# A change to a kernel

A Trainium2 kernel in Tile for eight cores. Each change is traced through the code before it is run; then its result is given, and at the end why.

## The reference

~~~python
import numpy as np
import jax
import jax.numpy as jnp
def _softmax(x, axis=-1):
    return jax.nn.softmax(x, axis=axis)
def _gelu(x):
    return jax.nn.gelu(x, approximate=True)
def _silu(x):
    return jax.nn.silu(x)
def _sigmoid(x):
    return jax.nn.sigmoid(x)
def _layernorm(x, axis=-1, eps=1e-05):
    m = jnp.mean(x, axis=axis, keepdims=True)
    v = jnp.var(x, axis=axis, keepdims=True)
    return (x - m) / jnp.sqrt(v + eps)
def _scatter_add(tgt, idx, src, axis=0):
    return tgt.at[idx].add(src)
def _segment_sum(src, seg, n):
    return jax.ops.segment_sum(src, seg, n)
kernel_name = 'mk_macaron_d1_jaxref_r8_fc11b5'
def setup_float32(seed: int=0):
    np.random.seed(seed)
    _w = jnp.asarray
    def _L0_attn_setup():
        import math
        import jax, jax.numpy as jnp
        import numpy as np
        EMBED_DIM = 128
        NUM_HEADS = 16
        HEAD_DIM = EMBED_DIM // NUM_HEADS
        def _xavier(key, fan_in, fan_out):
            lim = math.sqrt(6.0 / (fan_in + fan_out))
            return jax.random.uniform(key, (fan_out, fan_in), jnp.float32, -lim, lim)
        key = jax.random.key(0)
        kx, kq, kk, kv, ko = jax.random.split(key, 5)
        B, L = (4, 256)
        x = jax.random.normal(kx, (B, L, EMBED_DIM), jnp.float32)
        return {'x': x, 'wq': _xavier(kq, EMBED_DIM, EMBED_DIM), 'bq': jnp.zeros((EMBED_DIM,), jnp.float32), 'wk': _xavier(kk, EMBED_DIM, EMBED_DIM), 'bk': jnp.zeros((EMBED_DIM,), jnp.float32), 'wv': _xavier(kv, EMBED_DIM, EMBED_DIM), 'bv': jnp.zeros((EMBED_DIM,), jnp.float32), 'wo': _xavier(ko, EMBED_DIM, EMBED_DIM), 'bo': jnp.zeros((EMBED_DIM,), jnp.float32)}
    _L0_attn_in = _L0_attn_setup()
    def _L0_ffn_setup():
        import jax, jax.numpy as jnp
        import numpy as np
        EMB = 128
        FF = 4 * EMB
        def _ternary(w):
            scale = jnp.maximum(jnp.mean(jnp.abs(w)), 1e-08)
            w_t = jnp.clip(jnp.round(w / scale), -1.0, 1.0)
            return w + jax.lax.stop_gradient(w_t - w)
        key = jax.random.key(0)
        kx, k1, k2, kb1, kb2 = jax.random.split(key, 5)
        x = jax.random.normal(kx, (4, 256, EMB), dtype=jnp.float32)
        lim1 = 1.0 / np.sqrt(EMB)
        lim2 = 1.0 / np.sqrt(FF)
        W1 = jax.random.uniform(k1, (FF, EMB), jnp.float32, -lim1, lim1)
        b1 = jax.random.uniform(kb1, (FF,), jnp.float32, -lim1, lim1)
        W2 = jax.random.uniform(k2, (EMB, FF), jnp.float32, -lim2, lim2)
        b2 = jax.random.uniform(kb2, (EMB,), jnp.float32, -lim2, lim2)
        return {'x': x, 'W1': W1, 'b1': b1, 'W2': W2, 'b2': b2}
    _L0_ffn_in = _L0_ffn_setup()
    _d = {'L0_attn_x': _L0_attn_in['x'], 'L0_attn_wq': _L0_attn_in['wq'], 'L0_attn_bq': _L0_attn_in['bq'], 'L0_attn_wk': _L0_attn_in['wk'], 'L0_attn_bk': _L0_attn_in['bk'], 'L0_attn_wv': _L0_attn_in['wv'], 'L0_attn_bv': _L0_attn_in['bv'], 'L0_attn_wo': _L0_attn_in['wo'], 'L0_attn_bo': _L0_attn_in['bo'], 'L0_ffn_W1': _L0_ffn_in['W1'], 'L0_ffn_b1': _L0_ffn_in['b1'], 'L0_ffn_W2': _L0_ffn_in['W2'], 'L0_ffn_b2': _L0_ffn_in['b2']}
    _x0 = _d['L0_attn_x']
    _d['L0_attn_x'] = jax.random.normal(jax.random.fold_in(jax.random.key(0), 1), (16, 512, 128), dtype=_x0.dtype)
    del _x0
    return _d
def reference_float32(L0_attn_x, L0_attn_wq, L0_attn_bq, L0_attn_wk, L0_attn_bk, L0_attn_wv, L0_attn_bv, L0_attn_wo, L0_attn_bo, L0_ffn_W1, L0_ffn_b1, L0_ffn_W2, L0_ffn_b2):
    def _L0_attn_ref(x, wq, bq, wk, bk, wv, bv, wo, bo):
        import math
        import jax, jax.numpy as jnp
        import numpy as np
        EMBED_DIM = 128
        NUM_HEADS = 16
        HEAD_DIM = EMBED_DIM // NUM_HEADS
        def _xavier(key, fan_in, fan_out):
            lim = math.sqrt(6.0 / (fan_in + fan_out))
            return jax.random.uniform(key, (fan_out, fan_in), jnp.float32, -lim, lim)
        B, L, D = x.shape
        H, Dh = (NUM_HEADS, HEAD_DIM)
        def proj(w, b):
            return (jnp.einsum('bld,ed->ble', x, w) + b).reshape(B, L, H, Dh).transpose(0, 2, 1, 3)
        q, k, v = (proj(wq, bq), proj(wk, bk), proj(wv, bv))
        scale = 1.0 / math.sqrt(H)
        scores = jnp.einsum('bhqd,bhkd->bhqk', q, k) * scale
        attn = jax.nn.softmax(scores, axis=-1)
        out = jnp.einsum('bhqk,bhkd->bhqd', attn, v)
        out = out.transpose(0, 2, 1, 3).reshape(B, L, D)
        return jnp.einsum('bld,ed->ble', out, wo) + bo
    def _L0_ffn_ref(x, W1, b1, W2, b2):
        import jax, jax.numpy as jnp
        import numpy as np
        EMB = 128
        FF = 4 * EMB
        def _ternary(w):
            scale = jnp.maximum(jnp.mean(jnp.abs(w)), 1e-08)
            w_t = jnp.clip(jnp.round(w / scale), -1.0, 1.0)
            return w + jax.lax.stop_gradient(w_t - w)
        h = jnp.einsum('bsd,fd->bsf', x, _ternary(W1)) + b1
        h = jax.nn.gelu(h, approximate=False)
        out = jnp.einsum('bsf,df->bsd', h, _ternary(W2)) + b2
        return out
    x = L0_attn_x
    x = x + 0.5 * _L0_ffn_ref(_layernorm(x, axis=-1), L0_ffn_W1, L0_ffn_b1, L0_ffn_W2, L0_ffn_b2)
    x = x + _L0_attn_ref(_layernorm(x, axis=-1), L0_attn_wq, L0_attn_bq, L0_attn_wk, L0_attn_bk, L0_attn_wv, L0_attn_bv, L0_attn_wo, L0_attn_bo)
    x = x + 0.5 * _L0_ffn_ref(_layernorm(x, axis=-1), L0_ffn_W1, L0_ffn_b1, L0_ffn_W2, L0_ffn_b2)
    return x
_drawn_inputs = setup_float32
def setup_float32(seed=0):
    import zlib
    import numpy as np
    out = dict(_drawn_inputs(seed))
    spreads = {'L0_attn_bq': (0.0, 0.8),
     'L0_attn_bk': (0.0, 2.0),
     'L0_attn_bv': (0.0, 0.8),
     'L0_attn_bo': (0.0, 2.0)}
    factors = {'L0_attn_wq': 8.0,
     'L0_attn_wk': 8.0,
     'L0_attn_wv': 8.0,
     'L0_attn_wo': 8.0,
     'L0_ffn_b1': 8.0,
     'L0_ffn_b2': 64.0}
    for name, (base, spread) in spreads.items():
        noise = np.random.default_rng([zlib.crc32(name.encode()), seed]).standard_normal(out[name].shape)
        drawn = base * np.exp(spread * noise) if base else spread * noise
        out[name] = jnp.asarray(drawn.astype(out[name].dtype))
    for name, factor in factors.items():
        out[name] = (out[name] * factor).astype(out[name].dtype)
    return out
def setup_inputs():
    return {k: jnp.asarray(v).astype(jnp.bfloat16) for k, v in setup_float32(0).items()}
def reference(**inputs):
    out = reference_float32(**{k: v.astype(jnp.float32) for k, v in inputs.items()})
    return jax.tree.map(lambda v: v.astype(jnp.bfloat16), out)
~~~

## The kernel

This version passes the check below.

~~~python
import concourse.bass as bass
import concourse.tile as tile
from concourse import mybir
from concourse.masks import make_identity
F32 = mybir.dt.float32
F16 = mybir.dt.float16
U32 = mybir.dt.uint32
I32 = mybir.dt.int32
U16 = mybir.dt.uint16
BF16 = mybir.dt.bfloat16
ALU = mybir.AluOpType
ACT = mybir.ActivationFunctionType
AX = mybir.AxisListType
MS = 64.0
SHIFT = 60.0
ZMAX = 1e33
def input_shard_spec():
    return {"L0_attn_x": (("core_a", "core_b", "hbm"), None, None)}
def kernel(tc, ins, outs):
    nc = tc.nc
    x, out = ins["L0_attn_x"], outs[0]
    NB = x.shape[0]
    E = mybir.EngineType
    with (
        tc.tile_pool(name="const", bufs=1) as cp,
        tc.tile_pool(name="work", bufs=2) as wp,
        tc.tile_pool(name="pp", bufs=7) as pp,
        tc.tile_pool(name="psS", bufs=2, space=bass.MemoryType.PSUM) as psS,
        tc.tile_pool(name="psM", bufs=3, space=bass.MemoryType.PSUM) as psM,
        tc.manual_schedule(engines={E.PE, E.Activation, E.DVE, E.Pool}),
    ):
        xin = [cp.tile([128, 4, 128], BF16, name=f"xin{b}") for b in range(NB)]
        xv = [x[b].rearrange("(p c) d -> p c d", c=4) for b in range(NB)]
        w1 = cp.tile([128, 4, 128], BF16, name="w1")
        w2 = cp.tile([128, 512], BF16, name="w2")
        wl = {n: cp.tile([128, 128], BF16, name=n) for n in ("wq", "wk", "wv", "wo")}
        b1b = cp.tile([128, 4], BF16, name="b1b")
        b2b = cp.tile([128, 128], BF16, name="b2b")
        bob = cp.tile([128, 128], BF16, name="bob")
        brow = cp.tile([1, 1, 128], BF16, name="brow")
        bvc = cp.tile([128, 1], BF16, name="bvc")
        nc.scalar.dma_start(out=w1[:], in_=ins["L0_ffn_W1"].rearrange("(p c) d -> p c d", c=4))
        nc.sync.dma_start(out=xin[0][:], in_=xv[0])
        nc.sync.dma_start(out=w2[:], in_=ins["L0_ffn_W2"][:, :])
        nc.scalar.preload_act_table_set("gelu_and_others")
        nc.scalar.dma_start(out=xin[1][:], in_=xv[1])
        nc.sync.dma_start(out=b1b[:], in_=ins["L0_ffn_b1"].rearrange("(p c) -> p c", c=4))
        nc.sync.dma_start(out=b2b[:], in_=ins["L0_ffn_b2"][:].partition_broadcast(128))
        for n in ("wk", "wq", "wv", "wo"):
            nc.sync.dma_start(out=wl[n][:], in_=ins["L0_attn_" + n][:, :])
        nc.sync.dma_start(out=brow[:, 0, :], in_=ins["L0_attn_bq"].rearrange("(o e) -> o e", o=1))
        nc.sync.dma_start(out=bvc[:], in_=ins["L0_attn_bv"].rearrange("(e o) -> e o", o=1))
        nc.sync.dma_start(out=bob[:], in_=ins["L0_attn_bo"][:].partition_broadcast(128))
        idb = cp.tile([128, 128], BF16, name="idb")
        make_identity(nc, idb[:])
        nhalf = cp.tile([128, 4], F32, name="nhalf")
        nc.gpsimd.memset(nhalf[:], -0.5)
        wqk = cp.tile([128, 2, 2, 8, 16], BF16, name="wqk")
        nc.vector.memset(wqk[:].rearrange("p a g j i -> p (a g j i)").bitcast(U32), 0)
        nmax = []
        for i in range(2):
            t = cp.tile([128, 2, 16, 16], BF16, name=f"nmax{i}")
            nc.vector.memset(t[:].rearrange("p a h i -> p (a h i)").bitcast(U32), 0)
            nmax.append(t)
        onesf = cp.tile([128, 128], F32, name="onesf")
        nc.vector.memset(onesf[:], 1.0 / 65536.0)
        c256 = cp.tile([128, 128], BF16, name="c256")
        nc.vector.memset(c256[:], 1.0 / 256.0)
        c128 = cp.tile([128, 128], BF16, name="c128")
        nc.vector.memset(c128[:], 1.0 / 128.0)
        browp = cp.tile([1, 3, 16, 16], F16, name="browp")
        nc.vector.memset(browp[:].rearrange("p a h i -> p (a h i)").bitcast(U32), 0)
        idh = cp.tile([128, 128], F16, name="idh")
        nc.gpsimd.tensor_copy(out=idh[:], in_=idb[:])
        vx = cp.tile([128, NB * 16, 4, 9], F16, name="vx")
        nc.gpsimd.memset(vx[:, :, :, 8:9], 1.0)
        kt = []
        for b in range(NB):
            t = cp.tile([128, 4, 16, 16], F16, name=f"kt{b}")
            nc.gpsimd.memset(t[:].rearrange("p c h i -> p (c h i)").bitcast(U32), 0)
            kt.append(t)
        negm = cp.tile([128, 1], F16, name="negm")
        nc.gpsimd.memset(negm[:], -1.0 / 512.0)
        def stats(st, xs, c):
            nc.vector.bn_stats(out=st[:, c, :], in_=xs[:, c, :])
        def rstd(mv, st, rs, c0, n):
            for c in range(c0, c0 + n):
                nc.vector.bn_aggr(out=mv[:, c, :], in_=st[:, c, :])
            nc.gpsimd.tensor_scalar(out=rs[:, c0 : c0 + n], in0=mv[:, c0 : c0 + n, 1], scalar1=1.0, scalar2=1e-5, op0=ALU.mult, op1=ALU.add)
            nc.gpsimd.tensor_tensor(out=rs[:, c0 : c0 + n], in0=rs[:, c0 : c0 + n], in1=nhalf[:, :n], op=ALU.pow)
        def ln_tiles(n, tag):
            return [wp.tile([128, n, k] if k else [128, n], F32, tag=f"{tag}{nm}", name=nm) for nm, k in (("st", 6), ("mv", 2), ("rs", 0))]
        def ln_stats(xs, n, tag):
            st, mv, rs = ln_tiles(n, tag)
            for c0 in range(0, n, 2):
                stats(st, xs, c0)
                stats(st, xs, c0 + 1)
                rstd(mv, st, rs, c0, 2)
            return mv, rs
        def normalize(xs, n, tag, mv, rs, eng):
            xn = wp.tile([128, n, 128], F16, tag=tag + "xn", name="xn")
            for c in range(n):
                eng.tensor_scalar(out=xn[:, c, :], in0=xs[:, c, :], scalar1=mv[:, c, 0:1], scalar2=rs[:, c : c + 1],
                                  op0=ALU.subtract, op1=ALU.mult)
            return xn
        def turn(xn, n):
            ptt = psM.tile([128, n, 128], F16, tag="A", name="ptt")
            for c in range(n):
                nc.tensor.transpose(ptt[:, c, :], xn[:, c, :], idh[:])
            return ptt
        def ln_apply(xs, n, tag, mv, rs, xT=None):
            ptt = turn(normalize(xs, n, tag, mv, rs, nc.vector), n)
            if xT is None:
                xT = cp.tile([128, n, 128], F16, name=tag + "xT")
            nc.vector.tensor_copy(out=xT[:], in_=ptt[:])
            return xT
        def hidden(xT, n, tag):
            hs = wp.tile([128, 4, n, 128], F16, tag=tag + "h", name="hs")
            per = 8 // n
            for cc in range(4 // per if per < 4 else 1):
                ph = psS.tile([128, per if per < 4 else 4, n * 128], F32, tag="S", name="ph")
                k = min(per, 4)
                for i in range(k):
                    nc.tensor.matmul(out=ph[:, i, :], lhsT=w1T[:, cc * k + i, :], rhs=xT.rearrange("p n t -> p (n t)"), start=True, stop=True)
                for i in range(k):
                    c = cc * k + i
                    nc.scalar.activation(out=hs[:, c].rearrange("p n t -> p (n t)"), in_=ph[:, i, :], func=ACT.Gelu, bias=b1f[:, c : c + 1])
            return hs
        def project_out(hs, n, py, resid):
            nc.tensor.matmul(out=py[:], lhsT=c256[:], rhs=b2b[:].unsqueeze(1).to_broadcast([128, n, 128]), start=True, stop=False)
            if resid is not None:
                nc.tensor.matmul(out=py[:], lhsT=idb[:], rhs=resid, start=False, stop=False)
            for c in range(4):
                for t in range(n):
                    nc.tensor.matmul(out=py[:, t, :], lhsT=hs[:, c, t, :], rhs=w2T[:, c, :], start=False, stop=(c == 3 and t == n - 1))
        wsum = cp.tile([128, 2], F32, name="wsum")
        thr = cp.tile([128, 2], F32, name="thr")
        nthr = cp.tile([128, 2], F32, name="nthr")
        def tern_sum(w, i, name):
            junk = cp.tile([128, 512], BF16, name=name + "j")
            nc.scalar.activation(out=junk[:], in_=w, func=ACT.Abs, accum_out=wsum[:, i : i + 1])
            pm = psM.tile([128, 512], F32, tag="A", name="pm")
            nc.tensor.matmul(out=pm[:, 0:1], lhsT=onesf[:], rhs=wsum[:, i : i + 1], start=True, stop=True)
            return pm
        def tern_cut(w, i, val, name, pm):
            nc.vector.tensor_scalar(out=thr[:, i : i + 1], in0=pm[:, 0:1], scalar1=1e-8, scalar2=0.5, op0=ALU.max, op1=ALU.mult)
            nc.vector.tensor_scalar(out=nthr[:, i : i + 1], in0=thr[:, i : i + 1], scalar1=-1.0, scalar2=None, op0=ALU.mult)
            pos = cp.tile([128, 512], BF16, name=name + "p")
            nc.vector.tensor_scalar(out=pos[:], in0=w, scalar1=thr[:, i : i + 1], scalar2=val, op0=ALU.is_gt, op1=ALU.mult)
            neg = cp.tile([128, 512], BF16, name=name + "n")
            nc.vector.tensor_scalar(out=neg[:], in0=w, scalar1=nthr[:, i : i + 1], scalar2=val, op0=ALU.is_lt, op1=ALU.mult)
            t = cp.tile([128, 512], BF16, name=name + "t")
            nc.vector.tensor_tensor(out=t[:], in0=pos[:], in1=neg[:], op=ALU.subtract)
            return t
        w1f = w1[:].rearrange("p c d -> p (c d)")
        mv0, rs0 = ln_stats(xin[0], 4, "l10")
        pm1 = tern_sum(w1f, 0, "t1")
        pm2 = tern_sum(w2[:], 1, "t2")
        st1, mv1, rs1 = ln_tiles(4, "l11")
        for c in range(4):
            stats(st1, xin[1], c)
        t1 = tern_cut(w1f, 0, 1.0, "t1", pm1)
        w1T = cp.tile([128, 4, 128], F16, name="w1T")
        pt = psM.tile([128, 4, 128], BF16, tag="A", name="pt1")
        for c in range(4):
            nc.tensor.transpose(pt[:, c, :], t1[:, c * 128 : (c + 1) * 128], idb[:])
        nc.scalar.copy(out=w1T[:], in_=pt[:])
        b1f = cp.tile([128, 4], F32, name="b1f")
        nc.gpsimd.tensor_copy(out=b1f[:], in_=b1b[:])
        xn0 = normalize(xin[0], 4, "l10", mv0, rs0, nc.vector)
        ptt = turn(xn0, 4)
        rstd(mv1, st1, rs1, 0, 4)
        xT1 = [cp.tile([128, 4, 128], F16, name=f"l1{b}xT") for b in range(NB)]
        nc.vector.tensor_copy(out=xT1[0][:], in_=ptt[:])
        hs0 = hidden(xT1[0][:], 4, "f")
        t2 = tern_cut(w2[:], 1, 0.5, "t2", pm2)
        xn1 = normalize(xin[1], 4, "l11", mv1, rs1, nc.vector)
        w2T = cp.tile([128, 4, 128], F16, name="w2T")
        pt = psM.tile([128, 4, 128], BF16, tag="A", name="pt2")
        t2v = t2[:].rearrange("d (p c) -> d c p", c=4)
        for c in range(4):
            nc.tensor.transpose(pt[:, c, :], t2v[:, c, :], idb[:])
        nc.vector.tensor_copy(out=w2T[:], in_=pt[:])
        pt = psM.tile([128, 4, 128], BF16, tag="A", name="pt3")
        for i, n in enumerate(("wq", "wk", "wv", "wo")):
            nc.tensor.transpose(pt[:, i, :], wl[n][:], idb[:])
        for i in range(2):
            nc.vector.tensor_scalar(
                out=wqk[:, i, :, :, 0:8],
                in0=pt[:, i, :].rearrange("p (g j i) -> p g j i", g=2, j=8),
                scalar1=0.25 if i == 0 else 1.0, scalar2=None, op0=ALU.mult,
            )
        wkvo = cp.tile([128, 3, 128], BF16, name="wkvo")
        nc.vector.tensor_copy(out=wkvo[:], in_=pt[:, 1:4, :])
        ptt = turn(xn1, 4)
        nc.vector.tensor_copy(out=xT1[1][:], in_=ptt[:])
        ids = cp.tile([128, 128], BF16, name="ids")
        nc.gpsimd.tensor_scalar(out=ids[:], in0=idb[:], scalar1=1.0 / MS, scalar2=0.0, op0=ALU.mult, op1=ALU.add)
        one1 = cp.tile([1, 1], F16, name="one1")
        nc.gpsimd.memset(one1[:], 1.0)
        nc.gpsimd.tensor_scalar(out=browp[:, 0, :, 0:8], in0=brow[:, 0, :].rearrange("p (h i) -> p h i", h=16),
                                scalar1=0.25, scalar2=0.0, op0=ALU.mult, op1=ALU.add)
        nc.gpsimd.memset(browp[:, 1, :, 8:9], MS)
        nc.gpsimd.memset(browp[:, 2, :, 8:9], -SHIFT / MS)
        pb = psM.tile([128, 512], F32, tag="A", name="pb")
        for i in range(3):
            for g in range(2):
                nc.tensor.matmul(out=pb[:, i * 2 + g : i * 2 + g + 1], lhsT=browp[:, i, g * 8 : g * 8 + 8, :].rearrange("p j i -> p (j i)"),
                                 rhs=one1[:], start=True, stop=True)
        bqk = cp.tile([128, 6], F32, name="bqk")
        nc.vector.tensor_copy(out=bqk[:], in_=pb[:, 0:6])
        mask = cp.tile([128, 8], F32, name="mask")
        nc.vector.tensor_reduce(out=mask[:], in_=idb[:].rearrange("p (j i) -> p j i", j=8), axis=AX.X, op=ALU.add)
        py0 = psM.tile([128, 4, 128], F32, tag="po", bufs=1, name="py0")
        project_out(hs0, 4, py0, xin[0][:])
        mv, rs = ln_stats(py0, 4, "l20")
        bvb = cp.tile([128, 128], BF16, name="bvb")
        nc.gpsimd.tensor_copy(out=bvb[:], in_=bvc[:].to_broadcast([128, 128]))
        hs1 = hidden(xT1[1][:], 4, "f")
        nc.scalar.preload_act_table_set("exp_and_others")
        py1 = psM.tile([128, 4, 128], F32, tag="A", name="py1")
        project_out(hs1, 4, py1, xin[1][:])
        xn = normalize(py0, 4, "l20", mv, rs, nc.vector)
        x1 = [cp.tile([128, 4, 128], F32, name=f"x1_{b}") for b in range(NB)]
        nc.scalar.copy(out=x1[0][:], in_=py0[:])
        kT = [cp.tile([128, 2, 512], F16, name=f"k{b}") for b in range(NB)]
        kBD = cp.tile([128, NB * 16, 512], F16, name="kBD")
        kS = cp.tile([128, NB * 16, 128], F16, name="kS")
        qA = cp.tile([128, NB * 2, 512], F16, name="qA")
        xTs = [cp.tile([128, 4, 128], F16, name=f"xT2{b}") for b in range(NB)]
        xTc = [cp.tile([128, 4, 128], F16, name=f"xTc{b}") for b in range(NB)]
        def center(b, xn):
            pm = psM.tile([128, 512], F32, tag="A", name="pmean")
            for c in range(4):
                nc.tensor.matmul(out=pm[:, 0:1], lhsT=xn[:, c, :], rhs=negm[:], start=(c == 0), stop=(c == 3))
            nxb = wp.tile([128, 1], F32, tag="nxb", name="nxb")
            nc.vector.tensor_copy(out=nxb[:], in_=pm[:, 0:1])
            return nxb
        def project(b, i, g, on_act):
            dst = (qA[:, 2 * b + g, :], kT[b][:, g, :])[i]
            src = (xTs, xTc)[i][b]
            pq = psM.tile([128, 512], F32, tag="A", name="pq")
            nc.tensor.matmul(out=pq[:], lhsT=wqk[:, i, g].rearrange("p j i -> p (j i)"),
                             rhs=src[:].rearrange("p n t -> p (n t)"), start=True, stop=True)
            bias = bqk[:, i * 2 + g : i * 2 + g + 1]
            if on_act:
                nc.scalar.activation(out=dst, in_=pq[:], func=ACT.Identity, bias=bias)
            else:
                nc.vector.tensor_scalar(out=dst, in0=pq[:], scalar1=bias, scalar2=None, op0=ALU.add)
        def spread(b, h, eng):
            eng.tensor_scalar(out=kBD[:, 16 * b + h, :], in0=kT[b][:, h // 8, :], scalar1=mask[:, h % 8 : h % 8 + 1], scalar2=0.0, op0=ALU.mult, op1=ALU.add)
        def key_rows(b, on_act):
            pk = psM.tile([128, 4, 128], F32, tag="A", name="pk")
            for c in range(4):
                nc.tensor.matmul(out=pk[:, c, :], lhsT=xTc[b][:, c, :], rhs=wkvo[:, 0, :], start=True, stop=True)
            sq = wp.tile([128, 4, 16, 8], F32, tag="sq", name="sq")
            src = pk[:].rearrange("p c (h i) -> p c h i", h=16)
            if on_act:
                nc.scalar.activation(out=sq[:].rearrange("p c h i -> p c (h i)"), in_=pk[:], func=ACT.Square)
                for c in range(4):
                    nc.scalar.copy(out=kt[b][:, c, :, 0:8], in_=src[:, c])
            else:
                nc.vector.tensor_copy(out=kt[b][:, :, :, 0:8], in_=src)
                nc.gpsimd.tensor_tensor(out=sq[:], in0=kt[b][:, :, :, 0:8], in1=kt[b][:, :, :, 0:8], op=ALU.mult)
            return sq
        def select(b, sq):
            k = kt[b]
            n = wp.tile([128, 4, 16], F32, tag="n", name="n")
            nc.vector.tensor_reduce(out=n[:], in_=sq[:], axis=AX.X, op=ALU.add)
            yield
            m = wp.tile([128, 2, 16], U16, tag="m", name="m")
            nc.vector.tensor_tensor(out=m[:], in0=n[:, 2:4], in1=n[:, 0:2], op=ALU.is_gt)
            n2 = wp.tile([128, 2, 16], F32, tag="n2", name="n2")
            nc.vector.tensor_tensor(out=n2[:], in0=n[:, 2:4], in1=n[:, 0:2], op=ALU.max)
            nc.vector.copy_predicated(out=k[:, 0:2, :, 0:8], mask=m[:].unsqueeze(3).to_broadcast([128, 2, 16, 8]), data=k[:, 2:4, :, 0:8])
            yield
            m2 = wp.tile([128, 16], U16, tag="m2", name="m2")
            nc.vector.tensor_tensor(out=m2[:], in0=n2[:, 1], in1=n2[:, 0], op=ALU.is_gt)
            nc.vector.copy_predicated(out=k[:, 0, :, 0:8], mask=m2[:].unsqueeze(2).to_broadcast([128, 16, 8]), data=k[:, 1, :, 0:8])
            yield
            ptt = psM.tile([128, 2, 128], F16, tag="A", name="pks")
            for g in range(2):
                nc.tensor.transpose(ptt[:, g, :], k[:, 0, 8 * g : 8 * g + 8, :].rearrange("p j i -> p (j i)"), idh[:])
            ks = wp.tile([128, 2, 128], F16, tag="ks", name="ks")
            nc.vector.tensor_copy(out=ks[:], in_=ptt[:])
            return ks
        def spread_s(b, ks, h, eng):
            eng.tensor_scalar(out=kS[:, 16 * b + h, :], in0=ks[:, h // 8, :], scalar1=mask[:, h % 8 : h % 8 + 1], scalar2=0.0, op0=ALU.mult, op1=ALU.add)
        def values(b, on_act):
            pv = psM.tile([128, 4, 128], F32, tag="A", name="pv")
            for c in range(4):
                nc.tensor.matmul(out=pv[:, c, :], lhsT=xTs[b][:, c, :], rhs=wkvo[:, 1, :], start=True, stop=True)
            for c in range(4):
                src = pv[:, c].rearrange("p (h i) -> p h i", h=16)
                dst = vx[:, 16 * b : 16 * b + 16, c, 0:8]
                if on_act:
                    nc.scalar.copy(out=dst, in_=src)
                else:
                    nc.vector.tensor_copy(out=dst, in_=src)
        units = [(b, qh) for b in range(NB) for qh in range(2)]
        LAST = units[-1]
        items = [(u, h) for u in units for h in range(16)]
        qBt, pos_, Ps = {}, {}, {}
        x2 = {u: cp.tile([128, 2, 128], F32, name=f"x2{i}") for i, u in enumerate(units)}
        xT3t = [cp.tile([128, 4, 128], F16, name=f"xT3{b}") for b in range(NB)]
        xT3 = {(b, qh): xT3t[b][:, 2 * qh : 2 * qh + 2, :] for b, qh in units}
        zmax = cp.tile([128, 4], F32, name="zmax")
        def search(u, h):
            b, qh = u
            nm = nmax[units.index(u) % 2]
            for qc in range(2):
                c = qh * 2 + qc
                pa = psM.tile([128, 4, 128], F32, tag="A", name="pa")
                nc.tensor.matmul(out=pa[:], lhsT=qA[:, 2 * b + h // 8, c * 128 : c * 128 + 128], rhs=kS[:, 16 * b + h : 16 * b + h + 4, :], start=True, stop=True)
                nc.vector.tensor_reduce(out=nm[:, qc, h : h + 4, 8], in_=pa[:], axis=AX.X, op=ALU.max, negate=True)
        def shifted(u, g, heads):
            b, qh = u
            nm = nmax[units.index(u) % 2]
            pq = psM.tile([128, 256], F32, tag="A", name="pqB")
            for qc in range(2):
                nc.tensor.matmul(out=pq[:, qc * 128 : qc * 128 + 128], lhsT=nm[:, qc, 8 * g : 8 * g + 8, :].rearrange("p j i -> p (j i)"),
                                 rhs=ids[:], start=True, stop=True)
            t = wp.tile([128, 256], F16, tag="qB", bufs=4, name="qB")
            nc.vector.scalar_tensor_tensor(out=t[:], in0=pq[:], scalar=bqk[:, 4 + g : 5 + g], in1=qA[:, 2 * b + g, qh * 256 : qh * 256 + 256],
                                           op0=ALU.add, op1=ALU.add)
            for h in heads:
                qBt[u, h] = t
        def scores(u, h):
            b, qh = u
            s = psS.tile([128, 4, 256], F32, tag="S", name="s")
            for kc in range(4):
                nc.tensor.matmul(out=s[:, kc, :], lhsT=kBD[:, 16 * b + h, kc * 128 : kc * 128 + 128], rhs=qBt[u, h][:], start=True, stop=True)
            P = pp.tile([128, 4, 256], BF16, tag="P", name="P")
            nc.scalar.activation(out=P[:], in_=s[:], func=ACT.Exp)
            Ps[u, h] = P
        def weigh(u, h):
            b, qh = u
            if h == 0:
                pos_[u] = psM.tile([128, 2, 16, 9], F32, tag="po", bufs=1, name="po")
            for qc in range(2):
                for kc in range(4):
                    nc.tensor.matmul(out=pos_[u][:, qc, h, :], lhsT=Ps[u, h][:, kc, qc * 128 : qc * 128 + 128],
                                     rhs=vx[:, 16 * b + h, kc, :], start=(kc == 0), stop=(kc == 3))
        def finish(u, po, check):
            b, qh = u
            i = units.index(u)
            rz = wp.tile([128, 2, 16], F32, tag="rz", name="rz")
            nc.vector.reciprocal(out=rz[:], in_=po[:, :, :, 8])
            on = wp.tile([128, 2, 16, 8], F16, tag="on", name="on")
            nc.vector.tensor_tensor(out=on[:], in0=po[:, :, :, 0:8], in1=rz[:].unsqueeze(3).to_broadcast([128, 2, 16, 8]), op=ALU.mult)
            if check:
                nc.vector.tensor_reduce(out=zmax[:, i : i + 1], in_=po[:, :, :, 8], axis=AX.XY, op=ALU.max)
            yield
            ptt = psM.tile([128, 2, 128], F16, tag="A", name="pot")
            for qc in range(2):
                nc.tensor.transpose(ptt[:, qc, :], on[:, qc].rearrange("p h i -> p (h i)"), idh[:])
            oT = wp.tile([128, 2, 128], F16, tag="oT", name="oT")
            nc.vector.tensor_copy(out=oT[:], in_=ptt[:])
            yield
            pz = psM.tile([128, 2, 128], F32, tag="A", name="pz")
            nc.tensor.matmul(out=pz[:], lhsT=c128[:], rhs=bob[:].unsqueeze(1).to_broadcast([128, 2, 128]), start=True, stop=False)
            nc.tensor.matmul(out=pz[:], lhsT=bvb[:], rhs=wkvo[:, 2, :].unsqueeze(1).to_broadcast([128, 2, 128]), start=False, stop=False)
            for qc in range(2):
                nc.tensor.matmul(out=pz[:, qc, :], lhsT=oT[:, qc, :], rhs=wkvo[:, 2, :], start=False, stop=(qc == 1))
            nc.vector.tensor_tensor(out=x2[u][:], in0=pz[:], in1=x1[b][:, qh * 2 : qh * 2 + 2, :], op=ALU.add)
            yield
            st, mv, rs = ln_tiles(2, "l3")
            for c in range(2):
                stats(st, x2[u], c)
            rstd(mv, st, rs, 0, 2)
            yield
            xn = normalize(x2[u], 2, "l3", mv, rs, nc.vector if u == LAST else nc.gpsimd)
            yield
            if u != LAST:
                yield
            ptt = turn(xn, 2)
            nc.vector.tensor_copy(out=xT3[u], in_=ptt[:])
        def prepare(b):
            st, mv, rs = ln_tiles(4, f"l2{b}")
            for c in range(4):
                stats(st, x1[b], c)
                yield
            rstd(mv, st, rs, 0, 4)
            yield
            xn = normalize(x1[b], 4, f"l2{b}", mv, rs, nc.gpsimd)
            yield
            yield
            yield
            ptt = turn(xn, 4)
            yield
            nxb = center(b, xn)
            nc.vector.tensor_copy(out=xTs[b][:], in_=ptt[:])
            yield
            nc.vector.tensor_scalar(out=xTc[b][:], in0=xTs[b][:], scalar1=nxb[:, 0:1], scalar2=None, op0=ALU.add)
            yield
            sq = key_rows(b, False)
            yield
            project(b, 1, 0, True)
            yield
            yield
            t = select(b, sq)
            for _ in range(3):
                next(t)
                yield
            try:
                next(t)
            except StopIteration as e:
                ks = e.value
            project(b, 0, 0, True)
            for h in range(8):
                spread_s(b, ks, h, nc.gpsimd)
            yield
            project(b, 1, 1, True)
            for h in range(8, 16):
                spread_s(b, ks, h, nc.gpsimd)
            yield
            project(b, 0, 1, True)
            yield
            for h in range(16):
                spread(b, h, nc.gpsimd)
            values(b, False)
        nm2 = cp.tile([128, 4, 8, 16], BF16, name="nm2")
        nc.gpsimd.memset(nm2[:].rearrange("p c h i -> p (c h i)").bitcast(U32), 0)
        def redo(us):
            pall = cp.tile([128, NB * 16, 4, 9], F32, name="pall")
            qs = cp.tile([128, 512], F16, name="qs")
            qc_ = cp.tile([128, 512], F16, name="qc_")
            kc_ = cp.tile([128, 512], F16, name="kc_")
            vc = cp.tile([128, 4, 9], F16, name="vc")
            mx = cp.tile([128, 4], BF16, name="mx")
            Pr = cp.tile([128, 4, 512], BF16, name="Pr")
            bs = sorted({b for b, _ in us})
            with tc.For_i(2 * bs[0], 2 * bs[-1] + 2, 1) as bg:
                nc.vector.tensor_copy(out=qc_[:], in_=qA[:, bass.ds(bg, 1), :].rearrange("p o k -> p (o k)"))
                with tc.For_i(0, 8, 1) as j:
                    nc.vector.tensor_copy(out=kc_[:], in_=kBD[:, bass.ds(bg * 8 + j, 1), :].rearrange("p o k -> p (o k)"))
                    for qc in range(4):
                        pa = psM.tile([128, 512], F32, tag="A", name="ra")
                        nc.tensor.matmul(out=pa[:], lhsT=qc_[:, qc * 128 : qc * 128 + 128], rhs=kc_[:], start=True, stop=True)
                        nc.vector.tensor_reduce(out=mx[:, qc : qc + 1], in_=pa[:], axis=AX.X, op=ALU.max, negate=True)
                    nc.vector.tensor_copy(out=nm2[:, :, bass.ds(j, 1), 8], in_=mx[:].unsqueeze(2))
                pq = psM.tile([128, 512], F32, tag="A", name="rqB")
                for qc in range(4):
                    nc.tensor.matmul(out=pq[:, qc * 128 : qc * 128 + 128], lhsT=nm2[:, qc].rearrange("p j i -> p (j i)"),
                                     rhs=ids[:], start=True, stop=True)
                nc.vector.tensor_tensor(out=qs[:], in0=pq[:], in1=qc_[:], op=ALU.add)
                with tc.For_i(0, 8, 1) as j:
                    nc.vector.tensor_copy(out=kc_[:], in_=kBD[:, bass.ds(bg * 8 + j, 1), :].rearrange("p o k -> p (o k)"))
                    nc.vector.tensor_copy(out=vc[:], in_=vx[:, bass.ds(bg * 8 + j, 1), :, :].rearrange("p o c i -> p (o c) i"))
                    for half in range(2):
                        s = psS.tile([128, 2, 512], F32, tag="S", name="rs")
                        for i in range(2):
                            kc = half * 2 + i
                            nc.tensor.matmul(out=s[:, i, :], lhsT=kc_[:, kc * 128 : kc * 128 + 128], rhs=qs[:], start=True, stop=True)
                        nc.scalar.activation(out=Pr[:, half * 2 : half * 2 + 2, :], in_=s[:], func=ACT.Exp)
                    po = psM.tile([128, 4, 9], F32, tag="A", name="rpo")
                    for qc in range(4):
                        for kc in range(4):
                            nc.tensor.matmul(out=po[:, qc, :], lhsT=Pr[:, kc, qc * 128 : qc * 128 + 128], rhs=vc[:, kc, :],
                                             start=(kc == 0), stop=(kc == 3))
                    nc.vector.tensor_copy(out=pall[:, bass.ds(bg * 8 + j, 1), :, :].rearrange("p o c i -> p (o c) i"), in_=po[:])
            for b, qh in us:
                for _ in finish((b, qh), pall[:, 16 * b : 16 * b + 16, qh * 2 : qh * 2 + 2, :].rearrange("p h c i -> p c h i"), False):
                    pass
        def flagged(i, n):
            big = wp.tile([128, n], F32, tag=f"big{i}", name="big")
            nc.vector.tensor_scalar(out=big[:], in0=zmax[:, i : i + n], scalar1=ZMAX, scalar2=None, op0=ALU.is_gt)
            pf = psM.tile([128, 512], F32, tag="A", name="pf")
            nc.tensor.matmul(out=pf[0:1, 0:n], lhsT=one_col[:], rhs=big[:], start=True, stop=True)
            flag = wp.tile([1, 1], I32, tag=f"flag{i}", name="flag")
            nc.vector.tensor_reduce(out=flag[:], in_=pf[0:1, 0:n], axis=AX.X, op=ALU.max)
            return flag
        def guard(flag, us):
            v = nc.values_load(flag[0:1, 0:1], skip_runtime_bounds_check_because="only compared with zero")
            with tc.If(v > 0, preferred_fallthrough_block=False):
                redo(us)
        one_col = cp.tile([128, 1], F32, name="one_col")
        nc.gpsimd.memset(one_col[:], 1.0)
        ptt = turn(xn, 4)
        nxb = center(0, xn)
        nc.vector.tensor_copy(out=xTs[0][:], in_=ptt[:])
        nc.vector.tensor_scalar(out=xTc[0][:], in0=xTs[0][:], scalar1=nxb[:, 0:1], scalar2=None, op0=ALU.add)
        sq = key_rows(0, True)
        project(0, 0, 0, False)
        project(0, 1, 0, True)
        sel = select(0, sq)
        next(sel)
        next(sel)
        next(sel)
        spread(0, 0, nc.vector)
        spread(0, 1, nc.vector)
        try:
            next(sel)
        except StopIteration as e:
            ks = e.value
        for h in range(8):
            spread_s(0, ks, h, nc.vector)
        plan = []
        blocks = [(units[0], range(0, 4)), (units[0], range(4, 8)), (units[0], range(8, 16))]
        blocks += [(u, range(g * 8, g * 8 + 8)) for u in units[1:] for g in range(2)]
        due = None
        for u, hs_ in blocks:
            for h in hs_[::4]:
                plan.append((search, (u, h), 4))
                if due is not None:
                    plan.append(due)
                    due = None
            due = (shifted, (u, hs_[0] // 8, hs_), 0)
        plan.append(due)
        nxt = 0
        def ahead():
            nonlocal nxt
            fn, args, n = plan.pop(0)
            fn(*args)
            nxt += n
        def target(k):
            return min(64, k + 14 if k > 3 else (8, 12, 12, 16)[k])
        ahead()
        plan.insert(0, plan.pop(1))
        ahead()
        spread(0, 2, nc.vector)
        spread(0, 3, nc.vector)
        ahead()
        project(0, 1, 1, True)
        project(0, 0, 1, False)
        for h in range(4, 8):
            spread(0, h, nc.gpsimd)
        for h in range(8, 16):
            spread_s(0, ks, h, nc.gpsimd)
        for h in range(8, 16):
            spread(0, h, nc.gpsimd)
        nc.scalar.copy(out=x1[1][:], in_=py1[:])
        background = [prepare(1)]
        late = None
        ffn2 = []
        mine = {}
        ov = out.rearrange("(r b) (p c) d -> b p r c d", b=NB, c=4)
        def send(b, c0, n, py, x2s):
            m = cp.tile([128, n, 128], BF16, name=f"mine{b}{c0}")
            for i, t in enumerate(x2s):
                nc.vector.tensor_tensor(out=m[:, 2 * i : 2 * i + 2, :], in0=py[:, 2 * i : 2 * i + 2, :], in1=t[:], op=ALU.add)
            every = cp.tile([128, 8, n * 128], BF16, name=f"every{b}{c0}")
            with tc.collective(replica_groups=[list(range(8))], shared_outs=[every[:]], sems=1) as cc:
                (recv,) = cc.sems
                cc.remote_dma_broadcast_einops(every[:], m[:].rearrange("p n d -> p (n d)"), remote_sem=recv, repeat="R p f -> S p R f")
                cc.wait_inc(recv, 16, acquire=[every[:]])
            nc.sync.dma_start(out=ov[b][:, :, c0 : c0 + n, :], in_=every[:].rearrange("p r (c d) -> p r c d", c=n))
        def second():
            flag = flagged(0, 3)
            yield
            yield
            guard(flag, units[:3])
            yield
            nc.scalar.preload_act_table_set("gelu_and_others")
            hs = hidden(xT3t[0][:], 4, "f")
            hs2 = hidden(xT3[(1, 0)], 2, "f2")
            nc.scalar.preload_act_table_set("exp_and_others")
            yield
            py = psM.tile([128, 4, 128], F32, tag="A", name="py")
            project_out(hs, 4, py, None)
            send(0, 0, 4, py, [x2[(0, 0)], x2[(0, 1)]])
            yield
            py = psM.tile([128, 2, 128], F32, tag="A", name="py")
            project_out(hs2, 2, py, None)
            send(1, 0, 2, py, [x2[(1, 0)]])
        waiting = []
        hold = 0
        for k, (u, h) in enumerate(items):
            scores(u, h)
            waiting.append((u, h))
            while plan and (nxt < target(k) or (plan[0][2] == 0 and nxt - target(k) <= 0)):
                ahead()
            if k == 1:
                values(0, True)
            if background:
                try:
                    next(background[0])
                except StopIteration:
                    background.pop(0)
            if hold:
                hold -= 1
                continue
            for _ in range(2):
                if len(waiting) > 2:
                    pu, ph = waiting.pop(0)
                    weigh(pu, ph)
                    if ph == 15:
                        t = finish(pu, pos_[pu], True)
                        next(t)
                        background.insert(0, t)
                        if pu == units[2]:
                            background.append(second())
                        hold = 2
                        break
        for pu, ph in waiting:
            weigh(pu, ph)
        for t in background:
            for _ in t:
                pass
        nc.scalar.preload_act_table_set("gelu_and_others")
        t = finish(LAST, pos_[LAST], True)
        next(t)
        flag = flagged(3, 1)
        for _ in t:
            pass
        guard(flag, [LAST])
        hs = hidden(xT3[LAST], 2, "f2")
        py = psM.tile([128, 2, 128], F32, tag="A", name="py")
        project_out(hs, 2, py, None)
        send(1, 2, 2, py, [x2[LAST]])
~~~

## The check

Each version is built for the chip and then run in the instruction-level simulator with its race detector on. The run must end, and the outputs must be finite and agree with the reference within bounds. A version can fail by a data race, a semaphore race, a deadlock, NaN or inf, wrong values, a read of memory that it has not written, or a refusal by the build. The simulator fills memory that was never written with NaN and refuses most reads of bytes that still belong to an earlier tile. Tile gives a tile its slot at its first write; tiles of one tag take their slots in the order in which the code first writes them, while other ready work may be reordered; a deadlock over slots is found when the kernel is built.

## Change 1, to the kernel above

~~~diff
--- before.py
+++ after.py
@@ -12,7 +12,7 @@
 ACT = mybir.ActivationFunctionType
 AX = mybir.AxisListType
 MS = 64.0
-SHIFT = 60.0
+SHIFT = 70.0
 ZMAX = 1e33
 def input_shard_spec():
     return {"L0_attn_x": (("core_a", "core_b", "hbm"), None, None)}
~~~

### Trace

1. The single hunk changes the Python constant `SHIFT` from 60.0 to 70.0. Its only use is `nc.gpsimd.memset(browp[:, 2, :, 8:9], -SHIFT / MS)`. The fill of `browp` plane 2, column 8 of every head therefore becomes -70/64 = -1.09375 instead of -0.9375. Tile shapes, tags, PSUM banks, semaphores and instruction counts are untouched.

2. Is the value legal and exact? `browp` is F16 and 1.09375 = 35/32, which F16 holds exactly. The memset has the same engine, operand and size as before. The matmul with `one1` (1.0) for i = 2, g = 0 and 1 writes columns 4 and 5 of `pb`, and `bqk` takes them as F32. At partition 16j + 8 they hold -1.09375, and 0 elsewhere, since the plane was zeroed first by the U32 memset over all of `browp`.

3. Where does it go? `shifted` forms `t = pq + bqk[:, 4+g] + qA`. Row 16j + 8 of `pq` is the negated estimated maximum times 1/64, through `ids`. `qA` has 0 in that row, because `browp[:, 0]` fills only 0:8 and `wqk` has zeros past 0:8. On the key side `browp[:, 1, :, 8:9] = MS`, so `kT` row 8 is 64 and `mask` keeps it in `kBD` for its own head. The product is 64·(-m/64 - 70/64) = -m - 70. The exponent becomes s - m - 70.

4. Could everything underflow? `m` is the maximum over 128 selected keys of the 512, so the true maximum is at least `m`, apart from rounding. First trip: u = (0,0), h = 0 searches heads 0 to 3 in one `pa`, reduced per head; a middle search at h = 8 uses `kS` 8 to 11; the last, u = (1,1), h = 12, uses `kS` 28 to 31. Each head gets its own maximum. With a gap of zero, the largest term is e^-70, about 4e-31. `P` is BF16, with float32's exponent range, whose normal limit is about e^-87.3. Terms down to about e^-17 of the maximum survive; 512 lost terms of 3e-8 are about 1.5e-5 of the sum.

5. Does rounding of `m` upset that margin? `nmax` is BF16: for |m| between 256 and 512 the spacing is 2 and the error at most 1. Scores of that size are plausible, with q (scaled by 0.25) near 2 and k near 8 over eight dimensions, before biases. `qB` in F16 adds at most half of 2^-7 times 64 = 0.25 for values from 8 to 16. The same error hits every key of a query and cancels in the softmax. A total of two or three leaves a cutoff of e^-14, below 1e-6 per term. This suspicion does not reach the output.

6. Does the reciprocal stay finite? Z is at least about e^-73, so `rz` is at most about e^73 (5e31), below 3.4e38. `po` times `rz` is of the size of v, so `on` in F16 holds it as before. PSUM accumulates in F32, so small numerators near 1e-31 are ordinary normals.

7. Now the upper end, and `ZMAX = 1e33` (about e^76). A larger shift makes every Z smaller by e^10. The flag now rises for a gap near 146 instead of 136. Below it Z is under 1e33, and numerators are Z times v values of some tens, finite. `rz` near 1e-33 is still normal. Individual exponentials overflow only past e^88, a gap of 158, where Z already exceeds the limit. So overflow protection gains margin rather than losing it.

8. Does the fallback depend on the constant? `redo` adds `pq` and `qc_` without `bqk[:, 4+g]`, and takes the exact maximum over all 512 keys from `kBD`. `qc_` row 8 is 0, so the 64 in the key row contributes nothing to the search. It carries no `SHIFT`, and its sums normalise by themselves in `finish(..., False)`.

9. Ordering: the memset, its reader matmul and `bqk` copy are the same instructions with the same dependencies, and no wait or slot moves.

10. Weighing: the softmax is invariant to the constant, and both ends keep wide float32 room. The riskiest effect is the low end of `P`, closed by `P = pp.tile([128, 4, 256], BF16, ...)` with its e^-87 range against e^-70. The forecast is a pass.

Verdict before the run: it passes the check (chance of passing: 96 in 100).

### Result

The version passed the check.

## Why change 1 passed

A near version produced NaN or inf:

~~~text
concourse.bass_interp.WorkerFailure: Worker process crashed during simulation: 1 (exit code 1), 2 (exit code 1), 3 (exit code 1), 4 (exit code 1), 5 (exit code 1), 6 (exit code 1), 7 (exit code 1), 8 (exit code 1)
Worker 1 raised bass_rust.NonfiniteError: dt.float32@s_499_set:[[1024, 128], [1, 1024]]_acted has 401 nonfinite elements, 0.305938720703125%
(The other workers' errors are in this exception's `raised`, and on stderr.)
~~~

From that version to this one:

~~~diff
--- before.py
+++ after.py
@@ -13,5 +13,5 @@
 AX = mybir.AxisListType
 MS = 64.0
-SHIFT = -90.0
+SHIFT = 70.0
 ZMAX = 1e33
 def input_shard_spec():
~~~

The easiest break is the exponential's range, and the code decides it. `browp[:, 2, :, 8:9]` holds `-SHIFT / MS`, the key row holds `MS`, so the activation that writes `P` sees s - m - SHIFT. With 70, the key that set m gives about e^-70, or 4e-31, a normal float32 and BF16 number. Z and `rz` stay finite, and the common factor cancels in `finish`. A sampled maximum that falls short raises the exponent. Overflow then needs a gap near 158.7, and `ZMAX` flags Z above 1e33 (e^76) from a gap near 146, sending the block to `redo`.

The near version had -90, so the same instruction computed s - m + 90. The key that set m then gives e^90, about 1.2e39, above float32's 3.4e38, so inf. The message names `s_499_set` with 1024 columns on 128 partitions, the size of `s` as `[128, 4, 256]`; it is likely one `scores` tile. Its 401 nonfinite of 131072 elements fit at least about one overflowing key for each of 256 queries. `guard` could not help, since the simulator stopped at the activation. Only `SHIFT = 70.0` differs from that version.

On a chip. No chip run of this version is shown, and a pass in the simulator leaves that open.

The trace in hindsight. The forecast was right. Steps 3, 4 and 7 decided it: the exponent s - m - 70, its low end and its high end. Step 5 is loose in "Scores of that size are plausible, with q (scaled by 0.25) near 2 and k near 8 over eight dimensions, before biases": by the setup those sizes are standard deviations (a weight's is 8 · 0.153 / sqrt 3, about 0.71, and a normalised row of 128 makes it 8, times 0.25 for q), so a score's is about 2 · 8 · sqrt 8, or 45, and scores of 256 are rare. From 128 to 256 the BF16 spacing is 1 and the error at most 0.5, so for most queries its bound was looser than needed and its conclusion stands. The "v values of some tens" in step 7 fit the tail of the same scale, since `wv` is drawn like `wk` and gives v a standard deviation near 8. The result settles that the check's inputs stay in range and within the bounds. Whether any block took `redo` is not shown.

To carry over. When the constant shift inside an exponential changes, work out the exponent of the key that set the maximum, with the sign, and compare it with the float32 limits at both ends and with the threshold that triggers the fallback.
